# A change to a kernel

A Trainium2 kernel in raw Bass. Each change is traced through the code before it is run; then its result is given, and at the end why.

## The inputs

From the reference program:

~~~python
kernel_name = 'mk_xattn_seq_d2_seqx_r2_c9be3d'
~~~

The reference program's inputs, by name, type and shape:

~~~text
x: float32 [8, 100, 512]
ctx_1024: float32 [8, 722, 512]
L0_xattn_wq: float32 [512, 512]
L0_xattn_bq: float32 [512]
L0_xattn_wk: float32 [512, 512]
L0_xattn_bk: float32 [512]
L0_xattn_wv: float32 [512, 512]
L0_xattn_bv: float32 [512]
L0_xattn_wo: float32 [512, 512]
L0_xattn_bo: float32 [512]
L0_xattn_ln1_g: float32 [512]
L0_xattn_ln1_b: float32 [512]
L0_xattn_ln2_g: float32 [512]
L0_xattn_ln2_b: float32 [512]
L0_xattn_w1: float32 [512, 2048]
L0_xattn_b1: float32 [2048]
L0_xattn_w2: float32 [2048, 512]
L0_xattn_b2: float32 [512]
L1_xattn_Wq: float32 [512, 1024]
L1_xattn_Wk: float32 [512, 1024]
L1_xattn_Wv: float32 [512, 1024]
L1_xattn_Wfc: float32 [1024, 512]
L1_xattn_gamma: float32 [512]
L1_xattn_beta: float32 [512]
~~~

## The kernel

This version passes the check below. Parts that the changes do not touch are left out, as marked.

~~~python
import math
from contextlib import ExitStack
import concourse.bass as bass
from concourse import mybir
P = 128
B, SQ, SK, E = 8, 100, 722, 512
ROWS = B * SQ
ET = E // P
KT = -(-SK // P)
KROWS = [min(P, SK - P * t) for t in range(KT)]
# ... lines 11 to 17 stand in the diff
FT = FF // P
WS = 256.0
NCB = 4
HG = 4
# ... lines 22 to 27 left out
class Scope:
# ... lines 29 to 39 left out
    def ps(self, name, shape, dt=F32):
        return self.stack.enter_context(self.nc.psum_tensor(f"{self.name}_{name}", shape, dt))
    def sem(self, name):
        self.sems.append(self.nc.alloc_semaphore(f"{self.name}_{name}"))
# ... lines 44 to 62 left out
    def __init__(self, sc, jobs, rooms=()):
# ... lines 64 to 82 left out
def rows_stage(nc, name, ident16, res_d, w=None, lhs=(), res=None, bias=None, norm=None, keep=None, store=None, xT=None,
# ... lines 84 to 86 left out
    with Scope(nc, name) as sc:
# ... lines 88 to 209 left out
        def _(pool):
# ... lines 211 to 214 left out
            for i in range(-2, RT):
# ... lines 216 to 222 left out
                if T >= 0 and norm:
# ... lines 224 to 230 left out
                    pool.tensor_tensor(z[:r, T], z[:r, T], b_row[:r], ALU.add).then_inc(normed, 1)
        @blk.scalar
        def _(act):
            for T, r in enumerate(RROWS):
# ... lines 235 to 238 left out
                if xT is not None:
# ... lines 240 to 242 left out
                    act.copy(hi[:r, T % 3], z[:r, T]).then_inc(hi_made, 1)
# ... lines 244 to 246 left out
def mlp_up(nc, ident16, x_d, x1_d, xT, w_o, w_first, w, m_tiles, x1, b2_row, bias_col, scale, outT, vectors, b2_d, split, room, split_rooms):
    kt = xT.shape[2]
    late = range(EARLY, RT)
    with Scope(nc, "mlp_up") as sc:
# ... lines 251 to 255 left out
        f16_row = lambda i: flat[:, 12 * E + E * i:12 * E + E * (i + 1)]
        bo_row, g_row, b_row = (f32_row(i) for i in range(3))
        z = {T: f32_row(3 + i) for i, T in enumerate(late)}
# ... lines 259 to 265 stand in the diff
         rstd_made, centred, scaled, normed, part_hi_made, part_lo_made, turned, turn_copied) = (sc.sem(n) for n in (
             "power_set", "bo_loaded", "g_loaded", "b_loaded", "x1_loaded", "b2_loaded", "row_ready", "biased", "summed",
             "stats_made", "mv_made", "var_made", "rstd_made", "centred", "scaled", "normed", "part_hi_made", "part_lo_made",
             "turned", "turn_copied"))
        x_loaded = {T: sc.sem(f"x_loaded{T}") for T in late}
        blk = sc.block()
# ... lines 272 to 278 stand in the diff
            for T in late:
                sp.dma_start(x1[:RROWS[T], T], x_d[ROW0[T]:ROW0[T] + RROWS[T], :]).then_inc(x_loaded[T], 16)
            bo_d, g_d, b_d = vectors
            sp.dma_start(bo_row, bo_d.partition_broadcast(P)).then_inc(bo_loaded, 16)
# ... lines 283 to 285 left out
            sp.dma_start(x1[:, :EARLY], x1_d[:P * EARLY, :].rearrange("(t p) e -> p t e", p=P)).then_inc(x1_loaded, 16)
# ... lines 287 to 355 left out
        def _(dve):
            dve.memset(half_power[:], -0.5).then_inc(power_set, 1)
            for u, (m, n) in enumerate(uses):
                cols = slice(n * QHALF, (n + 1) * QHALF)
# ... lines 360 to 385 left out
        def _(pool):
            pool.wait_ge(power_set, 1)
            pool.wait_ge(bo_loaded, 16)
            for T in late:
                r = RROWS[T]
                pool.wait_ge(x_loaded[T], 16)
                pool.tensor_tensor(x1[:r, T], x1[:r, T], bo_row[:r], ALU.add).then_inc(biased, 1)
            pool.wait_ge(b_loaded, 16)
            for T in late:
# ... lines 395 to 398 left out
                pool.tensor_tensor(z[T][:r], z[T][:r], b_row[:r], ALU.add).then_inc(normed, 1)
class Slots:
    def __init__(self, layer):
        self.layer = layer
# ... lines 403 to 416 left out
        self.by_vector = (1, 5)
        self.out_hi_t, self.out_lo_t, self.out_t = (10, 12, 14) if layer == 0 else (7, 8, 9)
# ... lines 419 to 432 stand in the diff
        base = (s - self.units + 1) * self.n + j - ahead
# ... lines 434 to 445 stand in the diff
                T = self.row_tile(self.units - 1 if proj else self.units if scores else self.units + 1, j, self.row_turn)
                if T is not None:
                    uses.append(("row", T))
        return uses
    def kind(self, s):
        return (s // self.per + 1 < B if isinstance(s, int) else True, s < self.units, 1 <= s <= self.units, s >= 2)
    def misc_count(self, s, use):
        uses = [self.misc(*self.kind(q)) for q in range(s + 1)]
        if self.layer == 0:
            uses[0] = [("ctx", t) for t in range(KT)] + [("max", self.groups - 1)]
        return sum(len(u) for u in uses[:-1]) + uses[-1].index(use) + 1
def attention(nc, layer, ctx_d, ctxT_d, q_d, w_k, w_v, kb_col, vb_row, ident, ident16, eps, score_bias, outT,
              next_weights, queries, room=None, room_first=None, opening=None, closing=None):
    sl = Slots(layer)
    NG, NH, U = sl.groups, sl.heads, sl.units
    DK = 32 if layer == 0 else 64
    HPT = P // DK
    MR = 96 if layer == 0 else 64
    VC = 2 * DK + 1
    OC = VC if layer == 0 else DK + 1
# ... lines 466 to 472 left out
    with Scope(nc, f"attn{layer}") as sc:
# ... lines 474 to 501 left out
        late = sc.sb if layer == 0 else carve
        pv_sb = late("pv_sb", [P, 2, HG, OC])
        orecip = sc.sb("orecip", [P, 2, HG])
        o32 = late("o32", [P, E])
        oparts = late("oparts", [P, 2, E], F16)
# ... lines 507 to 510 left out
        if layer == 0:
            osum = sc.sb("osum", [P, HG, DK])
# ... lines 513 to 573 left out
        misc16 = misc32[:].bitcast(F16)
# ... lines 575 to 577 left out
        (proj_ready, proj_freed, k_hi_made, v_hi_made, max_ready, max_made, nm_hi_made, nm_made,
         misc_ready, misc_freed, sc_ready, exp_made, p_hi_made, pv_ready, pv_copied, recip_made,
         o_summed, o_normed, o_made, o_hi_made, o_lo_made) = (sc.sem(n) for n in (
             "proj_ready", "proj_freed", "k_hi_made", "v_hi_made", "max_ready", "max_made",
             "nm_hi_made", "nm_made", "misc_ready", "misc_freed", "sc_ready", "exp_made", "p_hi_made",
             "pv_ready", "pv_copied", "recip_made", "o_summed", "o_normed", "o_made",
             "o_hi_made", "o_lo_made"))
        p_lo_made = [sc.sem(f"p_lo_made{i}") for i in range(2)]
        stacked = [sc.sem(f"stacked{i}") for i in range(2)]
        q_loaded = [sc.sem(f"q_loaded{i}") for i in range(2)]
        ctxT_moved = [sc.sem(f"ctxT_moved{i}") for i in range(2)]
# ... lines 589 to 595 stand in the diff
            mid_loaded = [sc.sem(f"mid_loaded{T}") for T in range(EARLY)]
            mid_stored = [sc.sem(f"mid_stored{T}") for T in range(EARLY)]
            (bo_loaded, g2_loaded, b2_loaded, b1_loaded, mid_biased, mid_stats_made, mid_mv_made, mid_var_made,
             mid_rstd_made, mid_centred, mid_normed, mid_hi_made, mid_lo_made) = (sc.sem(n) for n in (
                 "bo_loaded", "g2_loaded", "b2_loaded", "b1_loaded", "mid_biased", "mid_stats_made",
                 "mid_mv_made", "mid_var_made", "mid_rstd_made", "mid_centred", "mid_normed", "mid_hi_made",
# ... lines 602 to 614 left out
        if layer == 0:
            c_loaded = [sc.sem(f"c_loaded{i}") for i in range(NCB)]
            c_hi_made, c_lo_made, k_lo_made = (sc.sem(n) for n in ("c_hi_made", "c_lo_made", "k_lo_made"))
# ... lines 618 to 648 left out
        def row_use(T):
            return NPROJ * (U - 1) + sl.row_place[T]
# ... lines 651 to 657 left out
        def lo_count(u, g, t):
            return (u * NG + g) * (KT // 2) + (t // 2 + 1)
        def prob_lo(eng, u, g, t):
            r = KROWS[t]
            eng.wait_ge(p_hi_made, (u * NG + g) * KT + (t + 1))
            eng.tensor_tensor(probs[:r, g % 2, 1, t, :HG * SQ], p32[:r, t % 3, :], probs[:r, g % 2, 0, t, :HG * SQ],
                              ALU.subtract).then_inc(p_lo_made[t % 2], 1)
# ... lines 665 to 668 left out
        def _(sp):
            def load_ctx_tile(b, t):
                n, r = ring(b, t), KROWS[t]
                if n is not None and n >= NCB:
                    used = n - NCB + (0 if n < 2 * NCB else KT - NCB if n < 3 * NCB else 2 * (KT - NCB)) + 1
                    sp.wait_ge(c_lo_made, used)
                    sp.wait_ge(stats_made, used)
                dst, sem, _count = context_tile(b, t)
                sp.dma_start(dst[:r], ctx_d[b, P * t:P * t + r, :]).then_inc(sem, 16)
# ... lines 678 to 697 left out
            def load_q(u, par, b):
# ... lines 699 to 703 left out
                else:
                    part = lambda a: q_d[a, h0:h0 + NH, :, bass.ds(b * SQ, SQ)].rearrange("h p r -> p h r")
# ... lines 706 to 712 left out
            def load_mid(T):
                sp.dma_start(mid[T], x_d[ROW0[T]:ROW0[T] + P, :]).then_inc(mid_loaded[T], 16)
            def store_mid(T):
                sp.wait_ge(proj_freed, row_use(T) + 1)
                sp.dma_start(x1_d[ROW0[T]:ROW0[T] + P, :], mid[T]).then_inc(mid_stored[T], 16)
# ... lines 718 to 733 left out
            def stack_k(u, par, i):
                if layer == 0:
                    sp.wait_ge(k_lo_made, 4 * u + 2 * i + 2)
                else:
                    sp.wait_ge(proj_freed, NPROJ * u + (4 * i + 4))
                tiles = slice(2 * i, 2 * i + 2)
                for j in range(HPT):
                    heads = slice(2 * HPT * i + j, 2 * HPT * (i + 1), HPT)
                    part = lambda a: knat[DK * j:DK * j + DK, tiles, a, :]
                    if layer == 0:
                        for row, a in enumerate((0, 1, 0)):
                            sp.dma_start(kstack[0][DK * row:DK * row + DK, par, heads, :], part(a)).then_inc(stacked[i], 16)
                    else:
                        sp.dma_start(kstack[0][:DK, par, heads, :], part(0)).then_inc(stacked[i], 16)
                        sp.dma_start(kstack[0][DK:, par, heads, :], part(1)).then_inc(stacked[i], 16)
                        sp.dma_start(kstack[1][:DK, par, heads, :], part(0)).then_inc(stacked[i], 16)
            def first_queries(tiles):
                sp.wait_ge(q_lo_made, 2 * tiles.stop)
                for j in range(HPT):
                    heads = slice(HPT * tiles.start + j, HPT * tiles.stop, HPT)
                    for row, a in enumerate((0, 0, 1)):
                        sp.dma_start(qstack[0][DK * row:DK * row + DK, 0, heads, :],
                                     qT[DK * j:DK * j + DK, a, tiles, 0, :SQ]).then_inc(q_first[tiles.start], 16)
# ... lines 757 to 763 left out
            if layer == 0:
                def unit(u, prep):
                    if u == U - 1:
                        sp.wait_ge(proj_ready, NPROJ * u)
                        sp.wait_ge(ctxT_moved[0], 16 * (B // 2))
                        load_mid(0)
                        sp.wait_ge(proj_freed, NPROJ * (u - 1) + 8)
                        sp.dma_start(bo_row, mid_vectors[0].partition_broadcast(P)).then_inc(bo_loaded, 16)
                        sp.dma_start(g2_row, mid_vectors[1].partition_broadcast(P)).then_inc(g2_loaded, 16)
                    load_q(u, u % 2, u)
                    if u == U - 1:
                        sp.dma_start(b2_row, mid_vectors[2].partition_broadcast(P)).then_inc(b2_loaded, 16)
                        load_mid(1)
                        sp.wait_ge(c_lo_made, KT * B)
                        sp.wait_ge(stats_made, KT * B)
# ... lines 779 to 785 stand in the diff
                    if u == U - 1:
                        store_mid(0)
                        sp.wait_ge(mid_stored[0], 16)
                        sp.wait_ge(mid_centred, 1)
                        load_mid(3)
# ... lines 791 to 800 stand in the diff
                    if prep:
                        store_rstd(u + 1)
                    if u + 2 < U:
                        load_ctx_tile(u + 2, 2)
                        load_ctx_tile(u + 2, 3)
                    if prep:
# ... lines 807 to 825 left out
                for t in range(NCB, KT):
                    load_ctx_tile(1, t)
                for i in range(2):
                    stack_k(0, 0, i)
                first_queries(slice(0, 1))
                first_queries(slice(1, 2))
                store_rstd(1)
                for t in range(NCB):
                    load_ctx_tile(2, t)
                load_rrow(1)
# ... lines 836 to 841 stand in the diff
                def unit(u, prep):
                    load_q(u, u % 2, u // 2)
# ... lines 844 to 849 left out
                    stack_k(u, u % 2, 0)
# ... lines 851 to 861 left out
            for u in range(1 - layer, U):
                unit(u, sl.kind(u)[0])
# ... lines 864 to 870 stand in the diff
                sp.wait_ge(b1_loaded, 16)
                for T in range(1, EARLY):
                    sp.wait_ge(mid_stored[T], 16)
# ... lines 874 to 887 left out
        def _(pe):
            def misc_wait(s, use, first=False):
                if not first:
                    pe.wait_ge(misc_freed, sl.misc_count(s, use) - 1)
            def ctx_transposes(b, t):
                r = KROWS[t]
                pe.wait_ge(c_lo_made, b * KT + (t + 1))
                misc_wait(b - 1, ("ctx", t), first=(b == 1 and t == 0))
# ... lines 896 to 930 left out
            def max_scores(u, par, g, hh):
                n_use = (u * NG + g) * HG + hh
# ... lines 933 to 936 left out
                elif hh == 0 and g == 0:
                    pe.wait_ge(q_loaded[par], 16 * NQ * (u // 2 if layer == 0 and par == 0 else u // 2 + 1))
                if h % (2 * HPT) == 0:
                    pe.wait_ge(stacked[h // (2 * HPT)], 16 * NSTACK * (u + 1))
# ... lines 941 to 947 stand in the diff
                                     kstack[0][:kr, par, h, n * HALF:(n + 1) * HALF], start=True, stop=True)
                last.then_inc(max_ready, 1)
            def max_transposes(s, G1, g):
                pe.wait_ge(nm_made, G1)
                misc_wait(s, ("max", g), first=(layer == 1 and s == 0))
                pe.transpose(misc16[:, :SQ], nmax_parts[:SQ, :], ident16[:SQ, :SQ]).then_inc(misc_ready, 1)
            def scores(s, u, par, g, t):
                n_use = (u * NG + g) * KT + t
                r = KROWS[t]
                if u == 0 and g == 1 and t == 0:
                    pe.wait_ge(onehot_placed[0], 16 * (NG - 1))
                if u == 1 and g == 0 and t == 0:
                    pe.wait_ge(onehot_placed[1], 16 * NG)
                if t == 0:
                    pe.wait_ge(misc_freed, sl.misc_count(s, ("max", g - 1)) if g else sl.misc_count(s - 1, ("max", NG - 1)))
# ... lines 963 to 975 left out
            def times_v(u, par, g, hh):
                G = u * NG + g
                if hh == 0:
                    for i in range(2):
                        pe.wait_ge(p_lo_made[i], (G + 1) * (KT // 2))
                    if g == 0:
                        pe.wait_ge(proj_freed, use(u, NPROJ - 1) + 1)
# ... lines 983 to 988 left out
                for t in range(KT):
                    r = KROWS[t]
                    v = vbuf[:r, par, t, h, :]
                    ph, pl = (probs[:r, g % 2, a, t, hh * SQ:hh * SQ + P] for a in range(2))
# ... lines 993 to 996 left out
                    else:
                        pe.matmul(p_pv[:, o:o + OC], ph, v[:, :OC], start=first, stop=False)
                        pe.matmul(p_pv[:, o:o + DK], ph, v[:, OC:], start=False, stop=False)
# ... lines 1000 to 1010 stand in the diff
            def row_products(T):
                r0, r = ROW0[T], RROWS[T]
# ... lines 1013 to 1018 stand in the diff
                    for i, (a, b) in enumerate(PARTS):
                        last = pe.matmul(p_proj[:r, row_use(T) % 2, :], outT[0][:, a, k, r0:r0 + r], next_weights[0][1 + b][:, k, :],
                                         start=(k + i == 0), stop=(k == ET - 1 and i == 2))
                last.then_inc(proj_ready, 1)
            def row_turn(s, T):
                r = RROWS[T]
                pe.wait_ge(mid_lo_made, T + 1)
                misc_wait(s, ("row", T))
# ... lines 1027 to 1030 left out
                last.then_inc(misc_ready, 1)
            def close_rows(T, half):
                r0, r = ROW0[T], RROWS[T]
                if T == 0 and half == 0:
                    pe.wait_ge(next_lo_made, ET * len(next_weights))
                    pe.wait_ge(proj_freed, NPROJ * U - 1)
                    pe.wait_ge(misc_freed, sl.misc_count(U - 1, ("out", 0)))
                if T == 1 and half == 0:
                    pe.wait_ge(proj_freed, NPROJ * U)
                if T == 2 and half == 0:
                    pe.wait_ge(max_made, U * NG * HG)
                if T >= 4 and half == 0:
                    pe.wait_ge(rows_summed, T - 3)
                if T == RT - 1:
                    pe.wait_ge(misc_freed, sl.misc_count(U + half, ("out", 0)))
                _src, w_hi, w_lo = next_weights[half]
                for k in range(ET):
                    for i, (a, b) in enumerate(PARTS):
                        last = pe.matmul(row_bank(T)[:r], outT[half][:, a, k, r0:r0 + r], (w_hi, w_lo)[b][:, k, :],
                                         start=(half == 0 and k + i == 0), stop=(half == 1 and k == ET - 1 and i == 2))
                if half == 1:
                    last.then_inc(rows_ready, 1)
# ... lines 1053 to 1059 stand in the diff
                if g == NG - 1 and proj and t == MAX_T:
                    max_transposes(s, s * NG + 1, g)
            def step(s, par, b, cpar, kind):
                prep, proj, has_scores, outs = kind
                for j in range(sl.n):
                    g, t = divmod(j, KT)
                    if g < NG - 1 and has_scores and t < HG:
                        max_scores(s - 1, 1 - par, g + 1, t)
                    if g == NG - 1 and proj and t < HG:
# ... lines 1069 to 1145 left out
            def turn(i):
# ... lines 1147 to 1150 left out
                src = cparts[:, i % 2] if i < KT else x_stage[:, (i - KT) % 2]
# ... lines 1152 to 1213 left out
        def _(act):
            def ctx_hi(b, t):
                r, n = KROWS[t], b * KT + t
                src, sem, count = context_tile(b, t)
# ... lines 1218 to 1240 left out
            def ctx_copy(b, t):
# ... lines 1242 to 1246 left out
                act.copy(ctxT[:, b % 2, :, :, P * t:P * t + r],
                         misc16.rearrange("p (a k s) -> p a k s", a=2, k=ET)[:, :, :, :r]).then_inc(misc_freed, 1)
            def k_hi(u, m):
                act.wait_ge(proj_freed, use(u, 2 * m + 1) + 1)
# ... lines 1251 to 1253 left out
            def evacuate(u, par, a):
                if a < 8 and layer == 0:
                    return
                if a < 8:
                    m, n = divmod(a, 2)
                    cols = slice(n * HALF, (n + 1) * HALF)
                    src = p_proj[:, a % 2, :HALF]
# ... lines 1261 to 1263 left out
                    act.activation(knat[:, m, 0, cols], src, ACT.Identity, scale=1.0 / WS).then_inc(k_hi_made, 1)
                else:
# ... lines 1266 to 1270 left out
                    if t == 0 and not (isinstance(u, int) and u < 2):
                        act.wait_ge(pv_ready, (u - 1) * NG)
                    act.activation(vbuf[:r, par, t, :, 0:DK], p_proj[:r, use(u, a) % 2, :].rearrange("p (h d) -> p h d", d=DK),
                                   ACT.Identity, scale=rstd[:r, par, t:t + 1] if layer == 0 else 1.0 / WS).then_inc(v_hi_made, 1)
            def out_hi(s):
                act.wait_ge(o_made, (s - 1) * NG)
# ... lines 1277 to 1282 stand in the diff
                if T >= 2:
                    act.wait_ge(misc_ready, sl.misc_count(U - 1 + (sl.row_base[T - 2] + sl.row_turn) // NSLOT, ("row", T - 2)))
                else:
                    act.wait_ge(misc_ready, sl.misc_count(U - 2, ("ctx", KT - 2 + T)))
                act.copy(cparts[:r, T % 2, 0, :], mid_z[T % 2][:r]).then_inc(mid_hi_made, 1)
            def row_copy(T):
                r0, r = ROW0[T], RROWS[T]
                act.wait_ge(misc_ready, sl.misc_count(U - 1 + (sl.row_base[T] + sl.row_turn) // NSLOT, ("row", T)))
                act.copy(outT[0][:, :, :, r0:r0 + r],
                         misc16.rearrange("p (a k s) -> p a k s", a=2, k=ET)[:, :, :, :r]).then_inc(misc_freed, 1)
            def step(s, par, b, cpar, kind):
                prep, proj, has_scores, outs = kind
                for j in range(sl.n):
                    g, t = divmod(j, KT)
                    if has_scores:
                        exp(s - 1, g, t)
                        if j > 0:
                            prob_hi(s - 1, *divmod(j - 1, KT))
                    if layer == 0 and prep:
                        if j in sl.c_hi:
                            ctx_hi(b + 1, sl.c_hi[j])
                        if j in sl.ctx and sl.ctx[j] not in sl.by_vector:
# ... lines 1305 to 1311 stand in the diff
                        act.wait_ge(next_loaded[ET * i + k], 16)
                        if i == 1:
# ... lines 1314 to 1329 left out
            def weight_hi(n, k):
                act.wait_ge(w_centred, ET * n + (k + 1))
                act.copy(weights[n][:, 0, k], wg[n % 2][:, k]).then_inc(w_hi_made, 1)
# ... lines 1333 to 1399 left out
        def _(dve):
            def ctx_stats(b, t):
                r = KROWS[t]
                src, sem, count = context_tile(b, t)
# ... lines 1404 to 1412 left out
            def ctx_lo(b, t):
                r, n = KROWS[t], b * KT + t
                src = context_tile(b, t)[0]
# ... lines 1416 to 1449 left out
            def place_max(s, use, par, g):
                dve.wait_ge(misc_ready, sl.misc_count(s, use))
                src = misc16[MR:MR + 2 * HG, :SQ].rearrange("p (o q) -> p o q", o=1).to_broadcast([2 * HG, HG, SQ])
                dve.tensor_copy(qstack[-1][MR:MR + 2 * HG, par, HG * g:HG * g + HG, :], src).then_inc(misc_freed, 1)
            def evacuate(u, par, a):
                if a < 8:
                    m, n = divmod(a, 2)
                    cols = slice(n * HALF, (n + 1) * HALF)
                    if layer == 0:
# ... lines 1459 to 1461 left out
                        if n == 0 and 4 * u + m >= 2:
                            dve.wait_ge(k_hi_made, 4 * u + (m - 1))
                            dve.wait_ge(k_lo_made, 4 * u + (m - 1))
                        dve.tensor_tensor(kscaled[:, m % 2, cols], p_proj[:, use(u, a) % 2, :HALF], rrow[:, par, cols],
                                          ALU.mult).then_inc(proj_freed, 1)
                    else:
                        dve.wait_ge(k_hi_made, 8 * u + (a + 1))
                        dve.scalar_tensor_tensor(knat[:, m, 1, cols], p_proj[:, a % 2, :HALF], 1.0 / WS, knat[:, m, 0, cols],
                                                 ALU.mult, ALU.subtract).then_inc(proj_freed, 1)
                else:
# ... lines 1472 to 1474 left out
                    dve.scalar_tensor_tensor(vbuf[:r, par, t, :, DK + 1:], p_proj[:r, use(u, a) % 2, :].rearrange("p (h d) -> p h d", d=DK),
                                             rstd[:r, par, t:t + 1] if layer == 0 else 1.0 / WS, vbuf[:r, par, t, :, 0:DK],
                                             ALU.mult, ALU.subtract).then_inc(proj_freed, 1)
            def copy_pv(u, g):
                G = u * NG + g
                dve.wait_ge(pv_ready, G + 1)
                if not (isinstance(u, int) and G < 2):
                    dve.wait_ge(o_normed if layer == 0 else o_made, G - 1)
# ... lines 1483 to 1488 stand in the diff
                out = outT[0 if layer == 0 else par]
# ... lines 1490 to 1495 stand in the diff
                dve.wait_ge(proj_freed, row_use(T) + 1)
                dve.bn_stats(stats[:r, T % 2, :], mid[T][:r]).then_inc(mid_stats_made, 1)
                dve.wait_ge(mid_stats_made, T + 1)
# ... lines 1499 to 1504 stand in the diff
                dve.scalar_tensor_tensor(mid_z[T % 2][:r], mid[T][:r], mv[:r, T, 0:1], g2_row[:r], ALU.subtract, ALU.mult).then_inc(mid_centred, 1)
            def row_final(T):
                z, r = mid_z[T % 2], RROWS[T]
                dve.wait_ge(mid_centred, T + 1)
                dve.wait_ge(mid_rstd_made, T + 1)
                dve.wait_ge(b2_loaded, 16)
                dve.scalar_tensor_tensor(z[:r], z[:r], mid_rstd[:r, T:T + 1], b2_row[:r], ALU.mult, ALU.add).then_inc(mid_normed, 1)
            def row_lo(T):
                r = RROWS[T]
                dve.wait_ge(mid_hi_made, T + 1)
                dve.tensor_tensor(cparts[:r, T % 2, 1, :], mid_z[T % 2][:r], cparts[:r, T % 2, 0, :], ALU.subtract).then_inc(mid_lo_made, 1)
            def sum_rows(T):
# ... lines 1517 to 1519 left out
                dve.scalar_tensor_tensor(res[T][:r], row_bank(T)[:r], 1.0 / WS, res[T][:r], ALU.mult, ALU.add).then_inc(rows_summed, 1)
# ... lines 1521 to 1525 left out
                dve.tensor_scalar(row_rstd[:r, T:T + 1], row_mv[:r, T, 1:2], last_eps, None, ALU.add).then_inc(row_var_made, 1)
                dve.wait_ge(g_loaded, 16)
                dve.scalar_tensor_tensor(res[T][:r], res[T][:r], row_mv[:r, T, 0:1], g_row[:r], ALU.subtract, ALU.mult).then_inc(rows_centred, 1)
            def finish_rows(T):
# ... lines 1530 to 1533 left out
                dve.scalar_tensor_tensor(res[T][:r], res[T][:r], row_rstd[:r, T:T + 1], b_row[:r], ALU.mult, ALU.add).then_inc(rows_made, 1)
            def step(s, par, b, cpar, kind):
                prep, proj, has_scores, outs = kind
                for j in range(sl.n):
# ... lines 1538 to 1550 left out
                    if layer == 0 and prep:
# ... lines 1552 to 1557 left out
                        if j == sl.row_t:
                            turn_rstd(s + 1)
                        if j in sl.ctx and sl.ctx[j] in sl.by_vector:
# ... lines 1561 to 1568 stand in the diff
                        if g < NG - 1 and has_scores:
                            place_max(s, ("max", g), 1 - par, g + 1)
                        if g == NG - 1 and proj:
                            place_max(s, ("max", g), par, 0)
                    if t == PV_T + HG - 1:
                        if g == 0 and outs:
                            copy_pv(s - 2, NG - 1)
                        if g > 0 and has_scores:
                            copy_pv(s - 1, g - 1)
                    if layer == 0 and (s, j) in sl.next_lo:
                        i, k = sl.next_lo[s, j]
                        dve.wait_ge(next_hi_made, ET * i + (k + 1))
                        dve.scalar_tensor_tensor(next_weights[i][2][:, k], next_stage(i, k), WS, next_weights[i][1][:, k],
                                                 ALU.mult, ALU.subtract).then_inc(next_lo_made, 1)
                    for i, k in next_tiles(s, j) if layer == 1 else ():
                        dve.wait_ge(next_hi_made, ET * i + (k + 1))
                        dve.scalar_tensor_tensor(next_weights[i][2][:, k], next_w32[i][:, k], WS, next_weights[i][1][:, k],
                                                 ALU.mult, ALU.subtract).then_inc(next_lo_made, 1)
# ... lines 1587 to 1592 stand in the diff
                        row_lo(sl.row_tile(s, j, sl.row_lo))
                    if sl.row_tile(s, j, sl.row_sum) is not None:
                        row_sum(sl.row_tile(s, j, sl.row_sum))
# ... lines 1596 to 1605 left out
                        finish_rows(RT - 3)
                        sum_rows(RT - 2)
                    if layer == 1 and s == U + 1 and j == sl.out_t + 1:
# ... lines 1609 to 1615 stand in the diff
                dve.wait_ge(q_made, u + 1)
                if layer == 1 and m >= RING:
                    dve.wait_ge(q_stored[m % RING], 16 * QPER * (m // RING))
# ... lines 1619 to 1621 left out
                dve.tensor_tensor(q_rows(1, m)[:, n], p32[:, u % 3, :], q_rows(0, m)[:, n], ALU.subtract).then_inc(q_lo_made, 1)
            def centre(n, k):
                dve.wait_ge(mean_ready, n + 1)
                dve.scalar_tensor_tensor(wg[n % 2][:, k], w32[n][:, k], g_scaled[:, k:k + 1], p_mean[n], ALU.mult, ALU.subtract).then_inc(w_centred, 1)
            def weight_lo(n, k):
                dve.wait_ge(w_hi_made, ET * n + (k + 1))
                dve.tensor_tensor(weights[n][:, 1, k], wg[n % 2][:, k], weights[n][:, 0, k], ALU.subtract).then_inc(w_lo_made, 1)
# ... lines 1629 to 1634 left out
            def x_lo(T):
                r = RROWS[T]
                dve.wait_ge(x_hi_made, T + 1)
                dve.scalar_tensor_tensor(x_stage[:r, T % 2, 1, :], x32[:r, T], x_rstd[:r, T:T + 1], x_stage[:r, T % 2, 0, :],
                                         ALU.mult, ALU.subtract).then_inc(x_lo_made, 1)
            dve.tensor_tensor(onehot[MR:MR + 2 * HG, :], ident[MR:MR + 2 * HG, MR:MR + HG],
                              ident[MR:MR + 2 * HG, MR + HG:MR + 2 * HG], ALU.add).then_inc(onehot_made, 1)
# ... lines 1642 to 1741 left out
        def _(pool):
# ... lines 1743 to 1750 left out
            def normalise(u, g):
                G = u * NG + g
                cols = slice(g * HG * DK, (g + 1) * HG * DK)
                out = o32[:SQ, cols].rearrange("p (h d) -> p h d", d=DK)
                recip = orecip[:SQ, g % 2, :].rearrange("p (h o) -> p h o", o=1).to_broadcast([SQ, HG, DK])
                pool.wait_ge(recip_made, G + 1)
                if g == 0 and not (isinstance(u, int) and u == 0):
                    pool.wait_ge(o_lo_made, u)
                if layer == 0:
                    pool.tensor_tensor(osum[:SQ], pv_sb[:SQ, g % 2, :, :DK], pv_sb[:SQ, g % 2, :, DK + 1:], ALU.add).then_inc(o_summed, 1)
                    pool.wait_ge(o_summed, G + 1)
                    pool.tensor_tensor(osum[:SQ], osum[:SQ], recip, ALU.mult).then_inc(o_normed, 1)
                    pool.wait_ge(o_normed, G + 1)
                    pool.tensor_tensor(o32[:SQ, cols], osum[:SQ].rearrange("p h d -> p (h d)"), vb_row[:SQ, cols], ALU.add).then_inc(o_made, 1)
                    pool.wait_ge(o_made, G + 1)
                else:
                    pool.tensor_tensor(out, pv_sb[:SQ, g % 2, :, :DK], recip, ALU.mult).then_inc(o_made, 1)
            def row_bias(T):
                pool.wait_ge(bo_loaded, 16)
                pool.wait_ge(mid_loaded[T], 16)
                pool.tensor_tensor(mid[T], mid[T], bo_row, ALU.add).then_inc(mid_biased, 1)
# ... lines 1772 to 1779 left out
            def out_lo(s):
                pool.wait_ge(o_hi_made, s - 1)
                pool.tensor_tensor(oparts[:SQ, 1, :], o32[:SQ, :], oparts[:SQ, 0, :], ALU.subtract).then_inc(o_lo_made, 1)
            def step(s, par, b, cpar, kind):
# ... lines 1784 to 1795 stand in the diff
                    if layer == 1 and t == PV_T + HG - 1:
                        if g == 0 and outs:
# ... lines 1798 to 1804 stand in the diff
                    if layer == 0 and s == U - 1 and j in sl.row_bias:
                        row_bias(sl.row_bias.index(j))
# ... lines 1807 to 1809 left out
                        row_rstds(4)
                    if layer == 1 and s == U + 1 and j == sl.out_t:
# ... lines 1812 to 1818 stand in the diff
                pool.tensor_scalar(dst, w32[n][:, 0], col[:, 0:1], None, ALU.mult).then_inc(pool_done, 1)
                for k in range(1, ET):
                    pool.wait_ge(pool_done, c + 2 * k - 1)
                    pool.tensor_scalar(pool_tmp, w32[n][:, k], col[:, k:k + 1], None, ALU.mult).then_inc(pool_done, 1)
                    pool.wait_ge(pool_done, c + 2 * k)
                    pool.tensor_tensor(dst, dst, pool_tmp, ALU.add).then_inc(sem if k == ET - 1 else pool_done, 1)
# ... lines 1825 to 1829 left out
            def ctx_lo(b, t):
# ... lines 1831 to 1833 left out
                pool.tensor_tensor(cparts[:r, t % 2, 1, :], context_tile(b, t)[0][:r], cparts[:r, t % 2, 0, :], ALU.subtract).then_inc(c_lo_made, 1)
            if layer == 0:
                done = [0]
                pool.wait_ge(vec_copied, 1)
                for k in range(ET):
                    pool.tensor_scalar(bias_spread[:, k, :], ones_mean[:], b_col[:, k:k + 1], float(E), ALU.mult, ALU.mult).then_inc(gain_spread, 1)
# ... lines 1840 to 1850 left out
def bass_two_cross_attentions(nc, x, ctx, wq, bq, wk, bk, wv, bv, wo, bo, ln1_g, ln1_b, ln2_g, ln2_b, w1, b1, w2, b2,
# ... lines 1852 to 1869 left out
    with Scope(nc, "kernel") as top:
# ... lines 1871 to 1878 left out
        with Scope(nc, "l0") as l0:
# ... lines 1880 to 1883 left out
            vb_row = l0.sb("vb_row", [P, E])
# ... lines 1885 to 1920 left out
def kernel(**inputs):
# ... lines 1922 to 1927 left out
    for name in _INS:
        a = _np.ascontiguousarray(inputs[name])
        arrays[f"in_{name}_dram"] = a
        args.append(nc.dram_tensor(f"in_{name}_dram", a.shape, _mybir.dt.from_np(a.dtype), kind="ExternalInput").ap())
    args.append(nc.dram_tensor("out_0_dram", (B, SQ, E), F32, kind="ExternalOutput").ap())
# ... lines 1933 to 1935 left out
~~~

## The check

Each version is built for the chip and then run in the instruction-level simulator with its race detector on. The run must end, and the outputs must be finite and agree with the reference within bounds. A version can fail by a data race, a semaphore race, a deadlock, NaN or inf, wrong values, a read of memory that it has not written, or a refusal by the build. The simulator fills memory that was never written with NaN and refuses most reads of bytes that still belong to an earlier tile.

## Change 1, to the kernel above

~~~diff
--- before.py
+++ after.py
@@ -11,7 +11,7 @@
 HALF = SK // 2
 ROW0, RROWS = [0, 128, 256, 384, 512, 640, 700], [128, 128, 128, 128, 128, 60, 100]
 RT = len(RROWS)
-EARLY = 4
+EARLY = 5
 QHALF = ROWS // 2
 H = 16
 FF = 4 * E
@@ -259,7 +259,7 @@
         parts = {T: (f16_row(2 * (i % 2)), f16_row(2 * (i % 2) + 1)) for i, T in enumerate(late)}
         weight_split = WeightSplit(sc, split, split_rooms)
         acc = sc.ps("acc", [P, 4, 512])
-        row_acc = sc.ps("row_acc", [P, 3, 512])
+        row_acc = sc.ps("row_acc", [P, 2, 512])
         tr = sc.ps("tr", [P, 2, ET, P], F16)
         acc_ready, made, hi_made, lo_made = (sc.sem(n) for n in ("acc_ready", "made", "hi_made", "lo_made"))
         (power_set, bo_loaded, g_loaded, b_loaded, x1_loaded, b2_loaded, row_ready, biased, summed, stats_made, mv_made, var_made,
@@ -272,7 +272,7 @@
         uses = [(m, n) for n in range(2) for m in range(m_tiles)]
         side = {0: 0, 2: 1, 6: 2, 10: 3, 14: 4, 18: 5, 22: 6}
         nth = lambda T: T - EARLY + 1
-        sum_at, norm_at, low_at, turn_at = ({u + 2 * i: T for i, T in enumerate(late)} for u in (4, 6, 8, 9))
+        sum_at, norm_at, low_at, turn_at = ({u + 2 * i: T for i, T in enumerate(late)} for u in (5, 7, 9, 12))
         @blk.sync
         def _(sp):
             weight_split.load(sp, 0)
@@ -419,14 +419,15 @@
         self.close = {i: divmod(i, 2) for i in range(10)} if layer == 1 else {}
         self.next = [4, 5, 10, 11]
         last = (B if layer == 0 else 2 * B) - 1
-        self.next_hi = {(last - 2, 20): (0, 0), (last - 2, 21): (0, 1), (last - 1, 20): (0, 2), (last - 1, 21): (0, 3),
+        self.next_hi = {(last - 2, 15): (0, 0), (last - 2, 16): (0, 1), (last - 1, 15): (0, 2), (last - 1, 16): (0, 3),
                         (last, 11): (1, 0), (last, 13): (1, 1), (last, 17): (1, 2), (last, 21): (1, 3)}
-        self.next_lo = {(last - 2, 22): (0, 0), (last - 2, 23): (0, 1), (last - 1, 22): (0, 2), (last - 1, 23): (0, 3),
+        self.next_lo = {(last - 2, 19): (0, 0), (last - 2, 20): (0, 1), (last - 1, 19): (0, 2), (last - 1, 20): (0, 3),
                         (last, 12): (1, 0), (last, 14): (1, 1), (last, 18): (1, 2), (last, 22): (1, 3)}
         self.row_bias = [3, 8, 13, 20]
-        self.row_base = [3, 9, 15, 21]
-        self.row_place = [4, 9, 13, 17]
-        self.row_acc, self.row_sum, self.row_pow, self.row_final, self.row_hi, self.row_lo, self.row_turn = 0, 2, 3, 4, 5, 7, 8
+        self.row_base = [3, 9, 15, 21, 45]
+        self.row_place = [4, 9, 13, 17, 18]
+        self.row_acc, self.row_sum, self.row_pow, self.row_centre, self.row_final, self.row_hi, self.row_lo, self.row_turn = 0, 2, 3, 3, 4, 5, 7, 8
+        self.shared_lo = {(last, g, t) for g in (2, 3) for t in (1, 3, 5)} if layer == 0 else set()
         self.units = B if layer == 0 else 2 * B
         self.per = self.units // B
     def row_tile(self, s, j, ahead):
@@ -434,12 +435,15 @@
         return self.row_base.index(base) if self.layer == 0 and base in self.row_base else None
     def misc(self, prep, proj, scores, outs):
         uses = []
+        layer0_end = self.layer == 0 and outs and not scores
         for j in range(self.n):
             g, t = divmod(j, KT)
             if prep and j in self.ctx:
                 uses.append(("ctx", self.ctx[j]))
+            if outs and j == self.out_t - 2 and layer0_end:
+                uses.append(("out", 0))
             if outs and j == self.out_t:
-                uses.append(("out", 0))
+                uses.append(("out", 1 if layer0_end else 0))
             if t == MAX_T and (scores if g < self.groups - 1 else proj):
                 uses.append(("max", g))
             if outs and not prep:
@@ -589,7 +593,7 @@
         if layer == 0:
             x1_d, mid_vectors, b1_d, b1_col = closing
             mid_room = [ctx_room[0][:, 2 * E * i:2 * E * (i + 1)].bitcast(F32) for i in range(5)]
-            mid = mid_room[:3] + mid_room[:1]
+            mid = mid_room[:3] + mid_room[:2]
             bo_row, g2_row, b2_row = rrow[:, 0, :E], mid_room[3], mid_room[4]
             mid_z = [c32[:, i, :] for i in range(2)]
             mid_rstd = sc.sb("mid_rstd", [P, EARLY])
@@ -779,7 +783,7 @@
                         load_next_tile(1, 0)
                         load_next_tile(1, 1)
                         load_mid(2)
-                    if prep:
+                    if prep and u > 1:
                         load_ctx_tile(u + 1, 4)
                         load_ctx_tile(u + 1, 5)
                     stack_k(u, u % 2, 0)
@@ -791,10 +795,11 @@
                         sp.wait_ge(k_lo_made, ET * U)
                         load_next_tile(1, 2)
                         load_next_tile(1, 3)
-                    stack_k(u, u % 2, 1)
                     if u in (U - 3, U - 2):
+                        sp.wait_ge(k_lo_made, ET * (u + 1))
                         load_next_tile(0, 2 * (u - U + 3))
                         load_next_tile(0, 2 * (u - U + 3) + 1)
+                    stack_k(u, u % 2, 1)
                     if u + 2 < U:
                         load_ctx_tile(u + 2, 0)
                         load_ctx_tile(u + 2, 1)
@@ -836,6 +841,8 @@
                 first_queries(slice(2, QM))
                 for m in range(QM):
                     store_queries(m)
+                for t in range(NCB, KT):
+                    load_ctx_tile(2, t)
                 queries_stored()
                 place_onehot([1])
             else:
@@ -864,7 +871,11 @@
             if layer == 0:
                 for i in range(2):
                     sp.wait_ge(ctxT_moved[i], 16 * (B // 2))
-                for T in range(1, EARLY - 1):
+                store_mid(1)
+                sp.wait_ge(mid_stored[1], 16)
+                sp.wait_ge(mid_centred, 2)
+                load_mid(4)
+                for T in range(2, EARLY - 1):
                     store_mid(T)
                 sp.dma_start(b1_col[:], b1_d.rearrange("(k p) -> p k", p=P), allow_slow_non_contiguous=True).then_inc(b1_loaded, 16)
                 store_mid(EARLY - 1)
@@ -941,7 +952,7 @@
                 if n_use >= 1:
                     pe.wait_ge(max_made, n_use - 1 if closing_max(u, g) else n_use)
                 if closing_max(u, g) and (g, hh) == (1, 1):
-                    pe.wait_ge(proj_freed, row_use(EARLY - 1) + 1)
+                    pe.wait_ge(proj_freed, row_use(EARLY - 2) + 1)
                 kr = MR if layer == 0 else P
                 for n in range(2):
                     last = pe.matmul(max_banks(u, g, hh)[:SQ, n, :HALF], qstack[0][:kr, par, h, :],
@@ -1000,11 +1011,11 @@
                         last = pe.matmul(p_pv[:, o:o + OC], pl, v[:, :OC], start=False, stop=end)
                 if hh == HG - 1:
                     last.then_inc(pv_ready, 1)
-            def out_transposes(s):
-                pe.wait_ge(o_lo_made, s - 1)
-                misc_wait(s, ("out", 0))
+            def out_transposes(s, part=0, ks=range(ET)):
+                pe.wait_ge(o_lo_made, s - 1 + part)
+                misc_wait(s, ("out", part))
                 for a in range(2):
-                    for k in range(ET):
+                    for k in ks:
                         o = (a * ET + k) * P
                         last = pe.transpose(misc16[:, o:o + SQ], oparts[:SQ, a, k * P:(k + 1) * P], ident16[:SQ, :SQ])
                 last.then_inc(misc_ready, 1)
@@ -1013,6 +1024,8 @@
                 if T == 0:
                     pe.wait_ge(next_lo_made, ET)
                 pe.wait_ge(proj_freed, row_use(T) - 1)
+                if T == EARLY - 1:
+                    pe.wait_ge(max_made, U * NG * HG)
                 last_batch = (r0 + r - 1) // SQ
                 pe.wait_ge(misc_freed, sl.misc_count(last_batch + 2, ("out", 0)))
                 for k in range(ET):
@@ -1053,7 +1066,12 @@
             def turns(s, kind, j):
                 _prep, proj, has_scores, outs = kind
                 g, t = divmod(j, KT)
-                if outs and j == sl.out_t:
+                if layer == 0 and s == U + 1:
+                    if j == sl.out_t - 2:
+                        out_transposes(s, 0, range(ET - 1))
+                    if j == sl.out_t:
+                        out_transposes(s, 1, range(ET - 1, ET))
+                elif outs and j == sl.out_t:
                     out_transposes(s)
                 if g < NG - 1 and has_scores and t == MAX_T:
                     max_transposes(s, (s - 1) * NG + (g + 2), g)
@@ -1277,6 +1295,12 @@
                 if not (isinstance(s, int) and s == 2):
                     act.wait_ge(misc_ready, sl.misc_count(s - 1, ("out", 0)))
                 act.copy(oparts[:SQ, 0, :], o32[:SQ, :]).then_inc(o_hi_made, 1)
+            def last_out_hi(part):
+                if part == 0:
+                    act.wait_ge(misc_ready, sl.misc_count(U, ("out", 0)))
+                act.wait_ge(o_made, U * NG - 1 + part)
+                cols = (slice(0, E - P), slice(E - P, E))[part]
+                act.copy(oparts[:SQ, 0, cols], o32[:SQ, cols]).then_inc(o_hi_made, 1)
             def row_hi(T):
                 r = RROWS[T]
                 act.wait_ge(mid_normed, T + 1)
@@ -1305,7 +1329,10 @@
                             ctx_copy(b + 1, sl.ctx[j])
                     if layer == 0 and proj and j in sl.k_hi:
                         k_hi(s, sl.k_hi[j])
-                    if outs and j == sl.out_hi_t:
+                    if layer == 0 and s == U + 1:
+                        if j in (3, sl.out_hi_t):
+                            last_out_hi((3, sl.out_hi_t).index(j))
+                    elif outs and j == sl.out_hi_t:
                         out_hi(s)
                     if layer == 0 and (s, j) in sl.next_hi:
                         i, k = sl.next_hi[s, j]
@@ -1483,6 +1510,29 @@
                 dve.tensor_copy(pv_sb[:SQ, g % 2, :, :], p_pv[:SQ, :HG * OC].rearrange("p (h c) -> p h c", c=OC)).then_inc(pv_copied, 1)
                 dve.wait_ge(pv_copied, G + 1)
                 dve.reciprocal(orecip[:SQ, g % 2, :], pv_sb[:SQ, g % 2, :, DK]).then_inc(recip_made, 1)
+            def shared_prob_lo(u, g, t):
+                if (g, t) == (2, 1):
+                    dve.wait_ge(p_lo_made[1], lo_count(u, g - 1, KT - 1))
+                prob_lo(dve, u, g, t)
+            def last_normalise():
+                cols = slice(E - P, E)
+                recip = orecip[:SQ, 1, :].rearrange("p (h o) -> p h o", o=1).to_broadcast([SQ, HG, DK])
+                dve.wait_ge(o_made, U * NG - 1)
+                dve.wait_ge(recip_made, U * NG)
+                dve.tensor_tensor(osum[:SQ], pv_sb[:SQ, 1, :, :DK], pv_sb[:SQ, 1, :, DK + 1:], ALU.add).then_inc(o_summed, 1)
+                dve.wait_ge(o_summed, U * NG)
+                dve.tensor_tensor(osum[:SQ], osum[:SQ], recip, ALU.mult).then_inc(o_normed, 1)
+                dve.wait_ge(o_normed, U * NG)
+                dve.tensor_tensor(o32[:SQ, cols], osum[:SQ].rearrange("p h d -> p (h d)"), vb_row[:SQ, cols], ALU.add).then_inc(o_made, 1)
+            def last_out_lo(part):
+                cols = (slice(0, E - P), slice(E - P, E))[part]
+                dve.wait_ge(o_hi_made, U + part)
+                dve.tensor_tensor(oparts[:SQ, 1, cols], o32[:SQ, cols], oparts[:SQ, 0, cols], ALU.subtract).then_inc(o_lo_made, 1)
+            def last_out_copy(part):
+                ks = (slice(0, ET - 1), slice(ET - 1, ET))[part]
+                dve.wait_ge(misc_ready, sl.misc_count(U + 1, ("out", part)))
+                src = misc16.rearrange("p (a k s) -> p a k s", a=2, k=ET)[:, :, ks, :SQ]
+                dve.tensor_copy(outT[0][:, :, ks, (B - 1) * SQ:], src).then_inc(misc_freed, 1)
             def out_copy(s, par, b):
                 dve.wait_ge(misc_ready, sl.misc_count(s, ("out", 0)))
                 src = misc16.rearrange("p (a k s) -> p a k s", a=2, k=ET)[:, :, :, :SQ]
@@ -1490,6 +1540,10 @@
                 dve.tensor_copy(out[:, :, :, bass.ds(b * SQ, SQ)], src).then_inc(misc_freed, 1)
             def row_sum(T):
                 r = RROWS[T]
+                if T == EARLY - 1:
+                    dve.wait_ge(mid_biased, T)
+                    dve.wait_ge(mid_loaded[T], 16)
+                    dve.tensor_tensor(mid[T], mid[T], bo_row, ALU.add).then_inc(mid_biased, 1)
                 dve.wait_ge(proj_ready, row_use(T) + 1)
                 dve.wait_ge(mid_biased, T + 1)
                 dve.scalar_tensor_tensor(mid[T][:r], p_proj[:r, row_use(T) % 2, :], 1.0 / WS, mid[T][:r], ALU.mult, ALU.add).then_inc(proj_freed, 1)
@@ -1499,6 +1553,9 @@
                 dve.bn_aggr(mv[:r, T, :], stats[:r, T % 2, :]).then_inc(mid_mv_made, 1)
                 dve.wait_ge(mid_mv_made, T + 1)
                 dve.tensor_scalar(mid_rstd[:r, T:T + 1], mv[:r, T, 1:2], eps, None, ALU.add).then_inc(mid_var_made, 1)
+            def row_centre(T):
+                r = RROWS[T]
+                dve.wait_ge(mid_mv_made, T + 1)
                 dve.wait_ge(g2_loaded, 16)
                 if T >= 2:
                     dve.wait_ge(mid_lo_made, T - 1)
@@ -1561,8 +1618,20 @@
                             ctx_copy(s + 1, sl.ctx[j])
                     if layer == 0 and proj and j in sl.k_lo:
                         k_lo(s, sl.k_lo[j])
-                    if outs and j == sl.out_t:
+                    if layer == 0 and s == U + 1:
+                        if j == 6:
+                            last_out_lo(0)
+                        if j == 7:
+                            last_normalise()
+                        if j == sl.out_lo_t:
+                            last_out_copy(0)
+                            last_out_lo(1)
+                        if j == sl.out_t:
+                            last_out_copy(1)
+                    elif outs and j == sl.out_t:
                         out_copy(s, par, b - 2 if layer == 0 else b - 1)
+                    if has_scores and j > 0 and (s - 1, *divmod(j - 1, KT)) in sl.shared_lo:
+                        shared_prob_lo(s - 1, *divmod(j - 1, KT))
                     if layer == 1 and has_scores and j > 0 and (t - 1) % 2:
                         prob_lo(dve, s - 1, *divmod(j - 1, KT))
                     if t == MAX_T:
@@ -1587,6 +1656,8 @@
                     if proj:
                         for a in sl.evac[j]:
                             evacuate(s, par, a)
+                    if sl.row_tile(s, j, sl.row_centre) is not None:
+                        row_centre(sl.row_tile(s, j, sl.row_centre))
                     if sl.row_tile(s, j, sl.row_final) is not None:
                         row_final(sl.row_tile(s, j, sl.row_final))
                     if sl.row_tile(s, j, sl.row_lo) is not None:
@@ -1609,7 +1680,7 @@
                         finish_rows(RT - 2)
                         sum_rows(RT - 1)
                         finish_rows(RT - 1)
-                if layer == 1 and has_scores:
+                if has_scores and (layer == 1 or (s - 1, NG - 1, KT - 1) in sl.shared_lo):
                     prob_lo(dve, s - 1, NG - 1, KT - 1)
             def split_queries(u):
                 m, n = divmod(u, 2)
@@ -1784,12 +1855,12 @@
                 prep, proj, has_scores, outs = kind
                 for j in range(sl.n):
                     g, t = divmod(j, KT)
-                    if has_scores and j > 0 and (layer == 0 or (t - 1) % 2 == 0):
+                    if has_scores and j > 0 and (layer == 0 or (t - 1) % 2 == 0) and (s - 1, *divmod(j - 1, KT)) not in sl.shared_lo:
                         prob_lo(pool, s - 1, *divmod(j - 1, KT))
                     if layer == 0 and prep and j == sl.var_t:
                         ctx_rstd(s + 1)
                     if layer == 0 and t == PV_T:
-                        if g < 2 and outs:
+                        if g < 2 and outs and (s - 2, NG - 2 + g) != (U - 1, NG - 1):
                             normalise(s - 2, NG - 2 + g)
                         if g >= 2 and has_scores:
                             normalise(s - 1, g - 2)
@@ -1798,7 +1869,7 @@
                             normalise(s - 2, NG - 1)
                         if g > 0 and has_scores:
                             normalise(s - 1, g - 1)
-                    if outs and j == sl.out_lo_t:
+                    if outs and j == sl.out_lo_t and not (layer == 0 and s == U + 1):
                         out_lo(s)
                     if sl.row_tile(s, j, sl.row_pow) is not None:
                         row_power_of(sl.row_tile(s, j, sl.row_pow))
@@ -1812,7 +1883,7 @@
                         row_rstds(RT - 2)
                     if layer == 1 and s == U + 1 and j == sl.out_t + 1:
                         row_rstds(RT - 1)
-                if layer == 0 and has_scores:
+                if layer == 0 and has_scores and (s - 1, NG - 1, KT - 1) not in sl.shared_lo:
                     prob_lo(pool, s - 1, NG - 1, KT - 1)
             def column_sum(dst, n, col, sem, count):
                 c = done[0]
~~~

### Trace

1. Hunks in order.
 - `EARLY` becomes 5; `mlp_up` keeps two late tiles, `row_acc` drops to 2 banks, and the four side schedules shift.
 - `Slots`: `next_hi`/`next_lo` slots move; row tile 4 gets base 45 and place 18; new `row_centre`, `shared_lo` and a second `("out", 1)` use of misc.
 - `mid` gets a fifth entry in room 1.
 - SP: tiles (2,4),(2,5) load in the preamble; next tiles load before `stack_k(…,1)`; `load_mid(4)` is new.
 - PE: closing wait uses `EARLY - 2`; `out_transposes` has parts; row 4 waits on `max_made`.
 - ACT: `last_out_hi`.
 - DVE: `shared_prob_lo`, `last_normalise`, `last_out_lo`, `last_out_copy`, row 4 bias, split `row_centre`.
 - Pool: matching exclusions.

2. `mlp_up`. `late` is (5, 6). PSUM: `acc` 4 banks, `row_acc` 2, and `tr` is 2·4·128·2 = 2048 bytes, 1 bank; 7 of 8. The schedules give sum {5:5, 7:6}, norm {7:5, 9:6}, low {9:5, 11:6}, turn {12:5, 14:6}. Assuming `m_tiles` is FF/P = 16, column half n=1 (rows 400 to 799) starts at use 16, after both turns; half n=0 needs rows below 400, which are early. `x1_d[:P * EARLY]` is 640 rows, exactly tiles 0 to 4. The indexing into `row_acc` and the declaration of `x1_d` are left out.

3. Row 4 timing, with 24 slots. Base 45 is step 8, j=21. Sum at 47 is step 8 j=23, power and centre at step 9 j=0, final j=1, hi j=2, lo j=4, turn j=5. `row_copy(4)` uses (45+8)//24 = 2, step U+1 = 9, agreeing with the turn. `misc` for step 9 then lists row 4 (j=5), out 0 (j=12), out 1 (j=14), the same order as PE issues them.

4. Does row 4 conflict in `p_proj`? Use 98+18 = 116 takes bank 0. `pe.wait_ge(proj_freed, row_use(T) - 1)` waits 115, covering uses 0 to 114, the previous occupant of that bank. Row 3 is use 115. The closing maxima may also occupy these banks, and `pe.wait_ge(max_made, U * NG * HG)` waits all 128. The last max is issued at step 8 j=15, before j=21, so this wait resolves. The closing maxima themselves wait row 3 freed (116), summed at step 7 j=23. Keeping EARLY-1 there would have needed row 4, but the hunk uses EARLY-2. Output rows 512 to 639 end in batch 6; the wait is on misc (8, out 0), copied at step 8 j=14. Closed.

5. Who still uses `mid_room[1]` when tile 4 lands? SP stores tile 1, waits `mid_stored[1]` and `mid_centred` 2. The centre is the last DVE reader, and bn_stats was completed before it through `mid_stats_made`. Tile 1's bias precedes its sum. Then `row_sum(4)` waits `mid_biased` 4 (all four Pool adds, hence `bo_loaded`), `mid_loaded[4]`, adds, and reaches 5. The increments are ordered by that wait. `store_mid(4)` waits 117, and the final loop waits `mid_stored[4]`.

6. `row_centre` was carved out of `row_sum`. It waits `mid_mv_made`, `g2_loaded`, `mid_lo_made` T-1. For T=4 that needs row 2's lo, made at step 7 j=22. `mid_z[0]` was last read by ACT for row 2 before that lo. `row_hi(4)` waits the row 2 turn, so `cparts[0]` is free. Does `mv` have index 4? Its declaration is left out.

7. Early load of (2,4). By the printed formula n=12: used = 12-4+4+1 = 13, so SP waits for context 2 tile 0's lo and stats, made in step 1. SP then delays `place_onehot([1])` and `load_q(1)`. These are needed by step 2's scores and by step 1's g=3 maxima, j≥18. A cycle would need the c_hi, lo or stats of tiles 0 and 1 of step 1 to lie at j=18 or later. The table is left out; six tiles per step with transposes to follow make that unlikely. `if prep and u > 1` prevents a double load, and ring order is kept.

8. Next tiles at u=5,6. The added `k_lo_made, ET * (u + 1)` is 4u+4, the same number `stack_k(u,·,1)` waits (4u+2+2), so the staging room has the same protection. ACT now waits for the load at j=15 rather than 20. DVE's last `k_lo` must not need ACT past j=15; `sl.k_hi` and `sl.k_lo` are left out, so this remains a small doubt. At 19 and 20, DVE waits `next_hi_made` from 15 and 16.

9. `shared_lo`: unit 7, g 2 and 3, t 1, 3, 5. All go to `p_lo_made[1]`. Before (2,1), DVE waits `lo_count(7,1,5)` = 29·3+3 = 90, Pool's last increment there; afterwards only DVE increments it. `p_lo_made[0]` stays with Pool. (2,1) runs at j=14, (3,3) at j=22, (3,5) after the loop; Pool skips precisely these. Could row 4's sum at j=23 stall DVE before (3,5)? It needs PE's j=21 product, `max_made`, and the load; the group 2 products before them need (2,5), done at DVE j=18. No cycle appears.

10. Final normalise. Pool runs G=30 at step 9 and skips (7,3). `copy_pv(7,3)` is at g=0, j≤5, before DVE's j=7. `last_normalise` waits `o_made` 31, so Pool has finished with `osum`, and `o_summed`/`o_normed` stand at 31; DVE raises each to 32 and waits on it. The Trainium skill's VectorE page says the pipeline flush does not make a same-engine read after write safe; each dependent pair here has its semaphore. The `o32` columns 384:512 were last read in batch 6; Pool's g=0 wait on `o_lo_made` 7, then `o_made` 31, covers that.

11. Split outputs. hi 0 waits `o_made` 31 (columns 0:384), giving `o_hi_made` 8; lo 0 at j=6 gives `o_lo_made` 8; PE part 0 waits 9-1+0 = 8. hi 1 at j=10 waits 32, reached at DVE j=7, giving 9. At j=12 DVE first copies part 0, then makes lo 1, giving 9; PE part 1 at j=14 waits 9 and the freed misc. DVE's j=12 wait on misc depends only on PE part 0, whose lo is already made. The lo 1 write touches columns 384:512 while PE part 0 reads 0:384. The copies read only transposed `k`. `row_copy(4)` writes `outT` rows 512:640, last copy 700:800, disjoint.

12. Is row 4's turn blocked by the new work? lo at DVE j=4 precedes `last_out_lo(0)` at j=6; ACT hi at j=2 precedes `last_out_hi(0)` at j=3, which waits on Pool's group 30 only. Pool's power at j=0 is ahead of that. No loop forms.

13. No fault is found. The riskiest new access is the DMA of tile 4 into `mid_room[1]`, closed by `sp.wait_ge(mid_stored[1], 16)` with `sp.wait_ge(mid_centred, 2)`. Residual doubt is a wait cycle through the earlier SP waits of steps 7 and 8, whose slot tables are unprinted. The forecast is that the version passes.

Verdict before the run: it passes the check (chance of passing: 82 in 100).

### Result

The version passed the check. It also gave the right result on a Trainium2 chip.

## Why change 1 passed

A near version deadlocked:

~~~text
DeadlockException: Deadlock detected!
simulate(): machine quiescent with 35 timeline(s) still parked — deadlock:
  core 0 I-10172: parked on SemWait { wait: SyncWait { sync_type: semaphore, id: 186, ant_name: Some("attn0_p_hi_made"), wait_mode: sem_ge_imm, wait_value: Some(169), wait_reg: None }, receive_overhead_ns: 35 }
  core 0 I-5710: parked on SemWait { wait: SyncWait { sync_type: semaphore, id: 175, ant_name: Some("attn0_proj_freed"), wait_mode: sem_ge_imm, wait_value: Some(117), wait_reg: None }, receive_overhead_ns: 29 }
[cut]
~~~

From that version to this one:

~~~diff
--- before.py
+++ after.py
@@ -953,5 +953,5 @@
                     pe.wait_ge(max_made, n_use - 1 if closing_max(u, g) else n_use)
                 if closing_max(u, g) and (g, hh) == (1, 1):
-                    pe.wait_ge(proj_freed, row_use(EARLY - 1) + 1)
+                    pe.wait_ge(proj_freed, row_use(EARLY - 2) + 1)
                 kr = MR if layer == 0 else P
                 for n in range(2):
~~~

The place most easily broken is the PE wait before the closing maxima. Row tile 4 takes use 98 + 18 = 116, and base 45 puts its product at step 8, j=21 and its sum at j=23. `closing_max(u, g) and (g, hh) == (1, 1)` is reached by PE at step 8, j=1. There, `pe.wait_ge(proj_freed, row_use(EARLY - 2) + 1)` asks for row 3: 98 + 17 + 1 = 116, raised by DVE at step 7, j=23.

The near version asked for `row_use(EARLY - 1) + 1` = 117. Only row 4's sum brings that count, and it needs a product that PE issues 20 slots later in its own stream. PE therefore waits for its own later work. The message's wait on `attn0_proj_freed` for 117 fits this. SP's `store_mid(4)` waits for the same count, but the one line that differs is PE's wait, and lowering it removed the deadlock. The wait on `attn0_p_hi_made` for 169 = 28·6 + 1, unit 7's first tile, is likely Pool's `prob_lo` held up behind it; the list is cut.

With four early tiles the old expression gave 116, so raising `EARLY` alone changes its meaning. The last early row no longer comes before the maxima. Its order is set the other way by `pe.wait_ge(max_made, U * NG * HG)`, 128, whose last maximum is issued at j=15, before j=21. The rule comes from the code: an in-order stream cannot wait for a count that its own later instruction must cause.

The trace in hindsight. The forecast was right. Step 4 decided it: it placed row 3's sum before the closing maxima and row 4's product after them, and saw that `EARLY-1` would need row 4.

Step 6 names only ACT's read of `mid_z[0]` for row 2, which does come before that lo. It leaves out that `row_lo(2)` on DVE reads `mid_z[0]` after it, and `mid_lo_made` 3 covers both reads. Step 12 is false in "waits on Pool's group 30 only": `last_out_hi(0)` also waits `misc_ready` for step 8's `("out", 0)`.

Steps 2, 6, 7 and 8 rested partly on left-out lines, and step 7 on a guess ("make that unlikely"). The pass settles the doubts about `mv`, the slot tables and wait cycles for this check; the chip run gave the right result.

To carry over. When a constant that counts tiles is raised, recompute each wait that names the last tile, and check that the tile's work is issued before that wait on the waiting engine's own stream.
